# A change to a kernel

A Trainium2 kernel in raw Bass. Each change is traced through the code before it is run; then its result is given, and at the end why.

## The inputs

From the reference program:

~~~python
kernel_name = 'mk_perceiver_d1_seqx_r8_c0bf85'
~~~

The reference program's inputs, by name, type and shape:

~~~text
x: float32 [32, 64, 128]
ctx_1024: float32 [32, 1601, 128]
L0_xattn_Wq: float32 [128, 1024]
L0_xattn_bq: float32 [1024]
L0_xattn_Wk: float32 [128, 1024]
L0_xattn_bk: float32 [1024]
L0_xattn_Wv: float32 [128, 1024]
L0_xattn_bv: float32 [1024]
L0_xattn_Wo: float32 [1024, 128]
L0_xattn_bo: float32 [128]
L0_attn_time_maa_k: float32 [1, 1, 128]
L0_attn_time_maa_v: float32 [1, 1, 128]
L0_attn_time_maa_r: float32 [1, 1, 128]
L0_attn_time_maa_g: float32 [1, 1, 128]
L0_attn_time_decay: float32 [16, 1]
L0_attn_time_faaaa: float32 [16, 1]
L0_attn_Wr: float32 [128, 128]
L0_attn_Wk: float32 [128, 128]
L0_attn_Wv: float32 [128, 128]
L0_attn_Wg: float32 [128, 128]
L0_attn_Wo: float32 [128, 128]
L0_attn_ln_w: float32 [128]
L0_attn_ln_b: float32 [128]
L0_ffn_W_fc: float32 [512, 128]
L0_ffn_ln_w: float32 [512]
L0_ffn_ln_b: float32 [512]
L0_ffn_W_proj: float32 [128, 512]
~~~

## The kernel

This version passes the check below. Parts that the changes do not touch are left out, as marked.

~~~python
from contextlib import ExitStack
import numpy as np
import concourse.bass as bass
from concourse import mybir
F32 = mybir.dt.float32
F32R = mybir.dt.float32r
ALU = mybir.AluOpType
ACT = mybir.ActivationFunctionType
X = mybir.AxisListType.X
P = 128
B, T, D = 32, 64, 128
NT = B * T // P
H, DK = 16, 64
HP = H // 2
RH, RN = 16, 8
HG = 4
NGR = RH // HG
FH = 512
NK = FH // P
SCALE = DK ** -0.5
GT = 2
NG = NT // GT
GTOK = GT * P
GB = GTOK // T
LN_EPS = 1e-5
GN_EPS = 1e-5 * 64
GAMMA_EPS = 1e-6
LN_X, LN_HIDDEN, LN_RWKV, LN_FFN = range(4)
K_V_Q = (1, 2, 0)
NCT = 4
MASKED = -3.0e38
DECAY_CAP = 1e30
COL_BQ, COL_BK, COL_MAA, COL_GNW, COL_GNB, COL_LNW, COL_LNB, COL_BV, NCOL = 0, 8, 16, 20, 21, 22, 26, 30, 38
C_ID, C_CEN, C_AVG, C_ONES, C_CAUSAL, C_EXP, C_LOWER, C_DIAG, C_HEADM, C_GNEPS, NCONST = (
    0, 128, 256, 384, 512, 576, 640, 704, 768, 772, 773)
def shape_constants():
    c = np.zeros((P, NCONST), np.float32)
    i = np.arange(P)
    t = np.arange(T)
    same = (i[:, None] // RN == i[None, :] // RN).astype(np.float32) / RN
    c[:, C_ID:C_CEN] = np.eye(P)
    c[:, C_CEN:C_AVG] = np.eye(P) - same
    c[:, C_AVG:C_ONES] = same
    c[:, C_ONES:C_CAUSAL] = 1.0 / (FH * D)
    c[:, C_CAUSAL:C_EXP] = np.where(t[None, :] > (i % T)[:, None], MASKED, 0.0)
    c[:, C_EXP:C_LOWER] = np.maximum(t[None, :] - (i % T)[:, None] - 1, 0)
    c[:, C_LOWER:C_DIAG] = t[None, :] > (i % T)[:, None]
    c[:, C_DIAG:C_HEADM] = t[None, :] == (i % T)[:, None]
    c[:, C_GNEPS] = GN_EPS
    c[:, C_HEADM:C_GNEPS] = (i[:, None] // RN) % HG == np.arange(HG)[None, :]
    return c
class Engine:
    def __init__(self, engine):
        self.engine, self.met = engine, {}
    def wait_ge(self, sem, count):
        if self.met.get(id(sem), 0) < count:
            self.met[id(sem)] = count
            self.engine.wait_ge(sem, count)
class Ring:
    def __init__(self, *banks):
        self.banks, self.emptied, self.n = banks, {}, 0
    def take(self, sem, count):
        i = self.banks[self.n % len(self.banks)]
        before = self.emptied.get(i)
        self.emptied[i] = (sem, count)
        self.n += 1
        return i, before
    def reserve(self, sem, count):
        i, before = self.take(sem, count)
        return i, before or (sem, 0)
    def ahead(self):
        return self.emptied.get(self.banks[self.n % len(self.banks)])
    def align(self):
        if self.n % len(self.banks) == len(self.banks) - 1:
            self.n += 1
def build_block(nc, x, ctxT, w_q, w_k, w_v, w_o, b_o, dec_u, cols, w_rwkv, w_fc, w_proj, consts, out):
    with ExitStack() as stack:
        def sb(name, shape, dt=F32):
            return stack.enter_context(nc.sbuf_tensor(name, shape, dt))
        def sem(name):
            return stack.enter_context(nc.semaphore(name))
# ... lines 82 to 84 left out
        cT = sb("cT", [P, NCT, GTOK])
        w_raw = sb("w_raw", [P, 3, H * DK])
        w_hi = sb("w_hi", [P, 3, H * DK], F32R)
        w_lo = sb("w_lo", [P, 3, H * DK], F32R)
        wo_hi, wo_lo = (sb(n, [P, HP, D], F32R) for n in ("wo_hi", "wo_lo"))
        bo_bc = sb("bo_bc", [P, D])
# ... lines 91 to 110 left out
        mixed = sb("mixed", [P, 4, GTOK])
        r_exp = w_raw[:, 0, :].rearrange("p (b m i) -> p b m i", m=HG, i=T)
        attw = w_raw[:, 1:3, :].rearrange("p a n -> p (a n)").rearrange("p (g s n) -> p g s n", g=NGR, s=GT)
        kT_sb = sb("kT_sb", [P, 2, GTOK])
        v_own = sb("v_own", [P, 2, GT, HG * (D + RN)])
# ... lines 116 to 120 left out
        wfc_raw, wpr_raw = h_tok[:, 0, :], h_tok[:, 1, :]
        hT = sb("hT", [P, NK, GTOK])
        diag = hT[:, 0:2, :].rearrange("p k (h i) -> p (k h) i", i=T)
        ternary = hT[:, 2:4, :].rearrange("p k n -> p (k n)")
        ln_stat = sb("ln_stat", [P, 4, GT, 6])
        ln_mv = sb("ln_mv", [P, 4, 2, GT, 2])
        ln_var, ln_rstd = (sb(n, [P, 4, 2, GT]) for n in ("ln_var", "ln_rstd"))
        ln_off = ln_var
        minus_half = sb("minus_half", [P, GT])
        psum = stack.enter_context(nc.psum_tensor("bank", [P, 8, 512], F32))
        bank = [psum[:, i, :] for i in range(8)]
        ident = const[:, C_ID:C_ID + P]
        centre = const[:, C_CEN:C_CEN + P]
        average = const[:, C_AVG:C_AVG + P]
        by_batch = lambda v: v[:, 0:GTOK].rearrange("p (b n) -> p b n", b=2)
        half_of = lambda c, par: par ^ (c & 1)
        flat = lambda v: v.rearrange("p t d -> p (t d)")
        def y_of(g):
            b = at["mixval", g, 0]
            return psum[:, b:b + 2, 0:GT * T]
        group_of = lambda g: x_tok[:, g * GT:(g + 1) * GT, :]
        xs_now = lambda g: xs[:, g % 2, :, 1:]
        ld_x, ld_c = ([sem(f"ld_{n}{i}") for i in range(4)] for n in ("x", "ctx"))
        ld_w = [[sem(f"ld_w{m}{half}") for half in range(2)] for m in "qkv"]
        ld_ident, ld_const, ld_col, ld_bo, ld_wo, ld_decu, ld_wrk, ld_fc, ld_proj = (
            sem("ld_" + n) for n in ("ident", "const", "col", "bo", "wo", "decu", "wrk", "fc", "proj"))
        xparts = ((0, 1), (1, 2), (2, 4), (4, NG))
        part_of = lambda g: next(i for i, (a, b) in enumerate(xparts) if a <= g < b)
        stored = sem("stored")
        w_hi_ok, w_lo_ok = sem("w_hi_ok"), sem("w_lo_ok")
        decay_exp, decay_neg, decay_pow, decay_low, decay_diag, decay_ok = (
            sem("decay_" + n) for n in ("exp", "neg", "pow", "low", "diag", "ok"))
        tern_abs, tern_mean, tern_thr, tern_below, tern_ok = (
            sem("tern_" + n) for n in ("abs", "mean", "thr", "below", "ok"))
        zero_ok, half_ok, zeros_ok = sem("zero_ok"), sem("half_ok"), sem("zeros_ok")
        x_normed, x_turned, xT_hi_ok, xT_lo_ok, cT_hi_ok, cT_lo_ok, bo_added = (
            sem(n) for n in ("x_normed", "x_turned", "xT_hi_ok", "xT_lo_ok", "cT_hi_ok", "cT_lo_ok", "bo_added"))
        qk_mm, qk_ok, v_mm, v_ok, scores_mm, masked, maxed, lessened, exped, summed, inverted, normed = (
            sem(n) for n in ("qk_mm", "qk_ok", "v_mm", "v_ok", "scores_mm", "masked", "maxed", "lessened", "exped",
                             "summed", "inverted", "normed"))
        probs_turned, probsT_ok, values_mm, values_ok, values_lo_ok, output_mm, out_kept, out_turned, x1_ok = (
            sem(n) for n in ("probs_turned", "probsT_ok", "values_mm", "values_ok", "values_lo_ok", "output_mm",
                             "out_kept", "out_turned", "x1_ok"))
        wo_hi_ok, wo_lo_ok = sem("wo_hi_ok"), sem("wo_lo_ok")
        x2_normed, x2_turned, xs_ok, xx_ok, mix_ok, kv_mm, kv_ok, rg_mm, r_ok, gate_ok = (
            sem(n) for n in ("x2_normed", "x2_turned", "xs_ok", "xx_ok", "mix_ok", "kv_mm", "kv_ok", "rg_mm", "r_ok",
                             "gate_ok"))
        attend_mm, decayed, mixval_mm, squared, var_mm, logged, root_ok = (
            sem(n) for n in ("attend_mm", "decayed", "mixval_mm", "squared", "var_mm", "logged", "root_ok"))
        gn_scaled, gated, rwkv_mm, x2_ok = (sem(n) for n in ("gn_scaled", "gated", "rwkv_mm", "x2_ok"))
        centre_mm, centred = sem("centre_mm"), sem("centred")
        bias_rows, value_bias_mm, bo_ok = sem("bias_rows"), sem("value_bias_mm"), sem("bo_ok")
        x3_normed, x3_turned, x3_hi_ok, x3_lo_ok, fc_mm, gelu_ok, fcT_mm, hT_ok, ffn_mm, bias_added, x3_ok = (
            sem(n) for n in ("x3_normed", "x3_turned", "x3_hi_ok", "x3_lo_ok", "fc_mm", "gelu_ok", "fcT_mm",
                             "hT_ok", "ffn_mm", "bias_added", "x3_ok"))
        wpr_scaled, wpr_mean, wpr_ok, bias_mm, bias_ok = (
            sem(n) for n in ("wpr_scaled", "wpr_mean", "wpr_ok", "bias_mm", "bias_ok"))
        ln_tiles, ln_mean, ln_eps, ln_ready, ln_shift, ln_offset = (
            [sem(f"ln_{what}{n}") for n in range(4)]
            for what in ("tiles", "mean", "eps", "ready", "shift", "offset"))
        banks = Ring(*range(8))
        at = {}
        def tensor(engine):
            pe = Engine(engine)
            def take(ring, key, freed, count):
                at[key], before = ring.take(freed, count)
                if before:
                    pe.wait_ge(*before)
                return bank[at[key]]
            def reserve(key, freed, count):
                at[key], before = banks.reserve(freed, count)
                return before
            def room():
                before = banks.ahead()
                if before:
                    pe.wait_ge(*before)
            def turn_tiles(b, src, turned):
                for j in range(GT):
                    if j == GT - 1:
                        room()
                    mm = engine.transpose(b[:, j * P:(j + 1) * P], src[:, j, :], ident)
                mm.then_inc(turned, 1)
            def zeros():
                pe.wait_ge(zeros_ok, 1)
                for _ in range(4):
                    engine.matmul(bank[7][:, 0:GTOK], zT[:, 0:P], zT[:, :], start=True, stop=True)
            def turn_x(g):
                b = take(banks, ("x", g), xT_lo_ok, g + 1)
                pe.wait_ge(ld_ident, 16)
                pe.wait_ge(x_normed, g + 1)
                turn_tiles(b, xn_tok[:, 0, :, :], x_turned)
            def project_qk(g, which, n):
                i = 8 * g + 4 * (1 - which) + n
                b = take(banks, ("qk", i), qk_ok, i + 1)
                hi, lo = ((xT_hi, xT_lo), (cT_hi, cT_lo))[which]
                part = (4, 0)[which] + n // 2 + 1
                pe.wait_ge(w_hi_ok, part)
                pe.wait_ge((xT_hi_ok, cT_hi_ok)[which], g + 1)
                for j in range(2):
                    w = slice((2 * n + j) * P, (2 * n + j + 1) * P)
                    o = b[:, j * GTOK:(j + 1) * GTOK]
                    engine.matmul(o, w_hi[:, which, w], hi[:, g % 2, :], start=True, stop=False)
                    pe.wait_ge(w_lo_ok, part)
                    engine.matmul(o, w_lo[:, which, w], hi[:, g % 2, :], start=False, stop=False)
                    pe.wait_ge((xT_lo_ok, cT_lo_ok)[which], g + 1)
                    if j == 1:
                        room()
                    mm = engine.matmul(o, w_hi[:, which, w], lo[:, g % 2, :], start=False, stop=True)
                mm.then_inc(qk_mm, 1)
            def project_v(g, n):
                i = 4 * g + n
                b = take(banks, ("v", i), v_ok, i + 1)
                tok = slice(n // 2 * P, (n // 2 + 1) * P)
                w = slice(n % 2 * 512, n % 2 * 512 + 512)
                part = 2 + n % 2 + 1
                pe.wait_ge(w_hi_ok, part)
                pe.wait_ge(cT_hi_ok, g + 1)
                engine.matmul(b[:, :], cT_hi[:, g % 2, tok], w_hi[:, 2, w], start=True, stop=False)
                pe.wait_ge(w_lo_ok, part)
                engine.matmul(b[:, :], cT_hi[:, g % 2, tok], w_lo[:, 2, w], start=False, stop=False)
                pe.wait_ge(cT_lo_ok, g + 1)
                room()
                engine.matmul(b[:, :], cT_lo[:, g % 2, tok], w_hi[:, 2, w], start=False, stop=True).then_inc(v_mm, 1)
            def scores(t, n):
                g, tt = t // GT, t % GT
                if n == 0:
                    free = [reserve(("scores", t, odd), masked, 2 * t + odd + 1) for odd in range(2)]
                pe.wait_ge(qk_ok, 8 * g + 4 + n + 1)
                for b in range(2):
                    for odd, par in ((0, 0), (0, 1), (1, 0), (1, 1)):
                        c = 2 * n + odd
                        dk = slice(par * DK, par * DK + DK)
                        queries = slice(half_of(c, par) * T, half_of(c, par) * T + T)
                        tok = slice(tt * P + b * T, tt * P + b * T + T)
                        if n == 0:
                            pe.wait_ge(*free[odd])
                        if n == 3 and b == odd == par == 1:
                            room()
                        mm = engine.matmul(bank[at["scores", t, odd]][queries, (2 * n + b) * T:(2 * n + b + 1) * T],
                                           q_sb[dk, g % 2, c, tok], k_sb[dk, g % 2, c, tok], start=True, stop=True)
                if n == 3:
                    mm.then_inc(scores_mm, 1)
            def turn_probs(t, n):
                b = take(banks, ("probs", t, n), probsT_ok, 2 * t + n + 1)
                pe.wait_ge(normed, t + 1)
                for k in range(4):
                    if k == 1:
                        pe.wait_ge(v_ok, 4 * (t // GT) + 2 * (t % GT) + n + 1)
                    if k == 3:
                        room()
                    mm = engine.transpose(b[:, k * P:(k + 1) * P],
                                          e_sb[:, t % 2, 4 * n + k, :, :].rearrange("p b k -> p (b k)"), ident)
                mm.then_inc(probs_turned, 1)
            def values(t, n):
# ... lines 275 to 279 left out
                for c in (2 * n, 2 * n + 1):
                    for b, par in ((0, 0), (1, 1), (0, 1), (1, 0)):
                        keys = slice(b * T, b * T + T)
                        h = 2 * c + par
                        if n == 0:
                            pe.wait_ge(*free[b])
                        if c == HP - 1 and (b, par) == (1, 0):
                            room()
                        mm = engine.matmul(bank[at["values", t, b]][par * DK:par * DK + DK, c * T:(c + 1) * T],
# ... lines 289 to 305 left out
            def turn_output(g):
                b = take(banks, ("turned", g), x1_ok, 2 * g + 2)
                pe.wait_ge(out_kept, g + 1)
                for j in range(GT):
                    if j == GT - 1:
                        room()
                    mm = engine.transpose(b[:, j * P:(j + 1) * P], oT[:, j * P:(j + 1) * P], ident)
                mm.then_inc(out_turned, 1)
            def turn_2(g):
                b = take(banks, ("x2", g), mix_ok, 4 * g + 4)
                pe.wait_ge(x2_normed, g + 1)
                turn_tiles(b, xn_tok[:, 1, :, :], x2_turned)
# ... lines 318 to 330 left out
            def rwkv_rg(g):
                b = take(banks, ("rg", g), gate_ok, g + 1)
                pe.wait_ge(ld_wrk, 16)
                pe.wait_ge(mix_ok, 4 * g + 3)
                engine.matmul(b[:, 0:GTOK], wrk[:, 0, :], mixed[:, 2, :], start=True, stop=True)
                pe.wait_ge(mix_ok, 4 * g + 4)
                engine.matmul(b[:, GTOK:2 * GTOK], wrk[:, 3, :], mixed[:, 3, :], start=True,
                              stop=True).then_inc(rg_mm, 1)
            def attend(g):
# ... lines 340 to 342 left out
                for tt in range(GT):
                    for n in range(NGR):
                        for par in range(2):
                            ch, seq = slice(32 * n, 32 * n + 32), 2 * tt + par
                            if tt == par == 0:
                                pe.wait_ge(*free[n])
                            if tt == GT - 1 and n == NGR - 1 and par == 1:
                                room()
                            mm = engine.matmul(
# ... lines 352 to 355 left out
            def mix_values(g):
                banks.align()
                free = [reserve(("mixval", g, par), gated, g + 1) for par in range(2)]
                for tt in range(GT):
                    for m in range(HG):
                        for n in range(NGR):
                            for par in range(2):
                                rows = slice(par * T, par * T + T)
                                if tt == m == 0:
                                    pe.wait_ge(decayed, 4 * g + n + 1)
                                    pe.wait_ge(*free[par])
                                if tt == GT - 1 and m == HG - 1 and n == NGR - 1 and par == 1:
                                    room()
                                mm = engine.matmul(
# ... lines 370 to 374 left out
            def variance(g):
                b = take(banks, ("var", g), logged, g + 1)
                pe.wait_ge(ld_const, 16)
                pe.wait_ge(squared, g + 1)
                engine.matmul(b[:, 0:GTOK], average, sq[:, :], start=True, stop=True).then_inc(var_mm, 1)
            def centre_v():
                b = take(banks, "centre", centred, 1)
                pe.wait_ge(ld_const, 16)
                pe.wait_ge(ld_wrk, 16)
                engine.matmul(b[:, 0:D], wrk[:, 2, :], centre, start=True, stop=True).then_inc(centre_mm, 1)
            def rwkv_out(g):
                b = take(banks, ("rwkv", g), x2_ok, g + 1)
                pe.wait_ge(gated, g + 1)
                for j in range(GT):
                    if j == GT - 1:
                        room()
                    mm = engine.matmul(b[:, j * D:(j + 1) * D], zT[:, j * P:(j + 1) * P], wrk[:, 4, :], start=True,
                                       stop=True)
                mm.then_inc(rwkv_mm, 1)
            def turn_3(g):
                b = take(banks, ("x3", g), x3_lo_ok, g + 1)
                pe.wait_ge(x3_normed, g + 1)
                turn_tiles(b, xn_tok[:, 2, :, :], x3_turned)
            def fc(g, j):
                b = take(banks, ("fc", g, j), gelu_ok, 2 * g + j + 1)
                pe.wait_ge(x3_lo_ok, g + 1)
                pe.wait_ge(tern_ok, 1)
                tok = slice(j * P, (j + 1) * P)
                engine.matmul(b[:, :], x3_lo[:, tok], wfc_t[:, :], start=True, stop=False)
                room()
                engine.matmul(b[:, :], x3_hi[:, tok], wfc_t[:, :], start=False, stop=True).then_inc(fc_mm, 1)
            def fc_channels(g, half):
                b = take(banks, ("fcT", g, half), hT_ok, 2 * g + half + 1)
                pe.wait_ge(x3_lo_ok, g + 1)
                pe.wait_ge(tern_ok, 1)
                for kk in range(2):
                    w = slice((2 * half + kk) * P, (2 * half + kk + 1) * P)
                    o = b[:, kk * GTOK:(kk + 1) * GTOK]
                    engine.matmul(o, wfc_t[:, w], x3_lo[:, :], start=True, stop=False)
# ... lines 414 to 417 left out
            def ffn_out(g):
                b = take(banks, ("ffn", g), x3_ok, g + 1)
                pe.wait_ge(wpr_ok, 1)
                for j in range(GT):
                    for k in range(NK):
                        pe.wait_ge(hT_ok, 2 * g + k // 2 + 1)
                        if j == GT - 1 and k == NK - 1:
                            room()
                        mm = engine.matmul(b[:, j * D:(j + 1) * D], hT[:, k, j * P:(j + 1) * P], wpr_c[:, k, :],
                                           start=(k == 0), stop=(k == NK - 1))
                mm.then_inc(ffn_mm, 1)
            def output_mean():
                b = take(banks, "wpr_mean", wpr_ok, 1)
                pe.wait_ge(ld_const, 16)
                pe.wait_ge(wpr_scaled, 1)
                for k in range(NK):
                    mm = engine.matmul(b[:, 0:D], const[:, C_ONES:C_ONES + P], wpr_c[:, k, :], start=(k == 0),
                                       stop=(k == NK - 1))
                mm.then_inc(wpr_mean, 1)
            def output_bias():
                b = take(banks, "ffn_bias", bias_ok, 1)
                pe.wait_ge(tern_ok, 2)
                pe.wait_ge(ld_col, 16)
                for k in range(NK):
                    mm = engine.matmul(b[:, 0:D], col[:, COL_LNB + k:COL_LNB + k + 1].to_broadcast([P, P]),
                                       wpr_t[:, k, :], start=(k == 0), stop=(k == NK - 1))
                mm.then_inc(bias_mm, 1)
            def value_bias():
                b = take(banks, "value_bias", bo_ok, 1)
                pe.wait_ge(ld_const, 16)
                pe.wait_ge(bias_rows, HP)
                engine.matmul(b[:, 0:D], const[:, C_ONES:C_ONES + P], sq[:, 0:D], start=True,
                              stop=True).then_inc(value_bias_mm, 1)
            def mean_abs(i):
                b = take(banks, ("mean", i), tern_thr, 2 * i + 2)
                pe.wait_ge(ld_const, 16)
                pe.wait_ge(tern_abs, i + 1)
                engine.matmul(b[:, 0:1], const[:, C_ONES:C_ONES + P], gamma[:, 3 * i:3 * i + 1], start=True,
                              stop=True).then_inc(tern_mean, 1)
# ... lines 457 to 779 left out
            variance(6)
            mix_values(7)
            rwkv_out(6)
            variance(7)
            fc(5, 0)
            ffn_out(4)
            fc_channels(5, 0)
            rwkv_out(7)
            fc_channels(5, 1)
            fc(5, 1)
            turn_3(6)
            ffn_out(5)
            fc_channels(6, 0)
            fc_channels(6, 1)
            fc(6, 0)
            fc(6, 1)
            turn_3(7)
            ffn_out(6)
            fc_channels(7, 0)
            fc(7, 0)
            fc(7, 1)
            fc_channels(7, 1)
            ffn_out(7)
        def scalar(engine):
            act = Engine(engine)
            def split_w(i):
                m, half = K_V_Q[i // 2], slice(i % 2 * 512, i % 2 * 512 + 512)
                act.wait_ge(ld_w[m][i % 2], 16)
                engine.activation(w_hi[:, m, half], w_raw[:, m, half], ACT.Copy).then_inc(w_hi_ok, 1)
            def split_c(g):
                act.wait_ge(ld_c[part_of(g)], 16)
                act.wait_ge(qk_mm, 8 * (g - 2) + 4)
                act.wait_ge(v_mm, 4 * (g - 2) + 4)
                engine.activation(cT_hi[:, g % 2, :], cT[:, g % NCT, :], ACT.Copy).then_inc(cT_hi_ok, 1)
            def split_x(g):
                act.wait_ge(x_turned, g + 1)
                act.wait_ge(qk_mm, 8 * (g - 2) + 8)
                engine.activation(xT_hi[:, g % 2, :], bank[at["x", g]][:, 0:GTOK], ACT.Copy).then_inc(xT_hi_ok, 1)
            def project(g, which, n):
                i = 8 * g + 4 * (1 - which) + n
                dst = (q_sb, k_sb)[which]
                bias = (COL_BQ, COL_BK)[which] + 2 * n
                act.wait_ge(ld_col, 16)
                act.wait_ge(qk_mm, i + 1)
                act.wait_ge(scores_mm, 2 * g - 2)
                for j in range(2):
                    done = engine.activation(dst[:, g % 2, 2 * n + j, :],
                                             bank[at["qk", i]][:, j * GTOK:(j + 1) * GTOK], ACT.Identity,
                                             bias=col[:, bias + j:bias + j + 1])
                done.then_inc(qk_ok, 1)
            def apply(n, g, dst, done):
                act.wait_ge(ln_offset[n], g + 1)
                for j in range(GT):
                    op = engine.activation(dst[:, j, :], x_tok[:, GT * g + j, :], ACT.Identity,
                                           bias=ln_off[:, n, g % 2, j:j + 1], scale=ln_rstd[:, n, g % 2, j:j + 1])
                op.then_inc(done, 1)
            def apply_x(g):
                act.wait_ge(x_turned, g)
                apply(LN_X, g, xn_tok[:, 0, :, :], x_normed)
            def apply_2(g):
                act.wait_ge(x2_turned, g)
                apply(LN_RWKV, g, xn_tok[:, 1, :, :], x2_normed)
            def apply_3(g):
                act.wait_ge(x3_turned, g)
                apply(LN_FFN, g, xn_tok[:, 2, :, :], x3_normed)
            def exponent(t):
                act.wait_ge(lessened, t + 1)
                act.wait_ge(probs_turned, 2 * t - 2)
                engine.activation(e_sb[:, t % 2, :, :, :], s_sb[:, t % 2, :, :, :], ACT.Exp,
                                  scale=SCALE).then_inc(exped, 1)
            def probs(t, n):
                act.wait_ge(probs_turned, 2 * t + n + 1)
                act.wait_ge(values_mm, t - 1)
                if t == 1:
                    act.wait_ge(bias_rows, HP)
                    act.wait_ge(wo_lo_ok, 1)
                engine.activation(pT_sb[:, t % 2, 4 * n:4 * n + 4, :].rearrange("p c q -> p (c q)"),
                                  bank[at["probs", t, n]][:, :], ACT.Copy).then_inc(probsT_ok, 1)
            def value(t):
                act.wait_ge(values_mm, t + 1)
                act.wait_ge(output_mm, t // GT)
                for b in range(2):
                    tok = slice(t % GT * P + b * T, t % GT * P + b * T + T)
                    engine.activation(o_hi[:, :, tok], bank[at["values", t, b]][:, :].rearrange("p (c q) -> p c q", c=HP),
                                      ACT.Copy).then_inc(values_ok, 1)
            def keep_output(g):
                act.wait_ge(output_mm, g + 1)
                act.wait_ge(out_turned, g)
                engine.activation(oT[:, :], bank[at["output", g]][:, 0:GTOK], ACT.Copy).then_inc(out_kept, 1)
            def split_wo():
                act.wait_ge(ld_wo, 16)
                engine.activation(wo_hi[:, :, :].rearrange("p c n -> p (c n)"), wo_raw, ACT.Copy).then_inc(wo_hi_ok, 1)
            def shifted(g):
                act.wait_ge(x2_turned, g + 1)
                act.wait_ge(xx_ok, g - 1)
                engine.activation(xs_now(g), bank[at["x2", g]][:, 0:GTOK].rearrange("p (b t) -> p b t", t=T),
                                  ACT.Copy).then_inc(xs_ok, 1)
            def receptance(g):
                act.wait_ge(w_lo_ok, 6)
                act.wait_ge(ld_const, 16)
                act.wait_ge(rg_mm, g + 1)
                act.wait_ge(attend_mm, g)
                for m in range(HG):
                    done = engine.activation(
                        r_exp[:, :, m, :], bank[at["rg", g]][:, 0:GTOK].rearrange("p (b i) -> p b i", i=T), ACT.Copy,
                        scale=const[:, C_HEADM + m:C_HEADM + m + 1])
                done.then_inc(r_ok, 1)
            def gate(g):
                act.wait_ge(rg_mm, g + 1)
                act.wait_ge(r_ok, g + 1)
                act.wait_ge(gated, g - 1)
                engine.activation(g_sb[:, g % 2, :], bank[at["rg", g]][:, GTOK:2 * GTOK], ACT.Gelu).then_inc(gate_ok, 1)
            def exp_and_log():
                engine.preload_act_table_set("natural_log_exp_and_others")
            def squares(g):
                act.wait_ge(value_bias_mm, 1)
                act.wait_ge(mixval_mm, g + 1)
                act.wait_ge(var_mm, g)
                engine.activation(by_batch(sq), y_of(g), ACT.Square).then_inc(squared, 1)
            def root(g):
                act.wait_ge(ld_const, 16)
                act.wait_ge(var_mm, g + 1)
                act.wait_ge(root_ok, g)
                engine.activation(gn_log[:, :], bank[at["var", g]][:, 0:GTOK], ACT.Ln,
                                  bias=const[:, C_GNEPS:C_GNEPS + 1]).then_inc(logged, 1)
                act.wait_ge(logged, g + 1)
                act.wait_ge(gn_scaled, g)
                engine.activation(gn_rstd[:, :], gn_log[:, :], ACT.Exp, scale=-0.5).then_inc(root_ok, 1)
            def split_3(g):
                act.wait_ge(x3_turned, g + 1)
                act.wait_ge(fc_mm, 2 * g)
                act.wait_ge(fcT_mm, 2 * g)
                engine.activation(x3_hi[:, :], bank[at["x3", g]][:, 0:GTOK], ACT.Copy).then_inc(x3_hi_ok, 1)
            def gelu(g, j):
                act.wait_ge(fc_mm, 2 * g + j + 1)
                act.wait_ge(tern_ok, 2)
                act.wait_ge(ln_tiles[LN_HIDDEN], 2 * g)
                engine.activation(h_tok[:, j, :], bank[at["fc", g, j]][:, :], ACT.Gelu).then_inc(gelu_ok, 1)
            def gelu_channels(g, half):
                act.wait_ge(fcT_mm, 2 * g + half + 1)
                act.wait_ge(ffn_mm, g)
                act.wait_ge(decay_ok, 2)
                act.wait_ge(tern_ok, 2)
                engine.activation(hT[:, 2 * half:2 * half + 2, :].rearrange("p k n -> p (k n)"),
                                  bank[at["fcT", g, half]][:, :], ACT.Gelu).then_inc(hT_ok, 1)
            def centre_v():
                act.wait_ge(centre_mm, 1)
                engine.activation(wv_c[:, :], bank[at["centre"]][:, 0:D], ACT.Copy).then_inc(centred, 1)
            def decay_rate():
                act.wait_ge(ld_decu, 16)
                engine.activation(decu_bc[:, 0:RH], decu_bc[:, 0:RH], ACT.Exp).then_inc(decay_exp, 1)
            def decay_powers(half):
                act.wait_ge(ld_const, 16)
                act.wait_ge(decay_neg, 1)
                for h in range(half * RH // 2, (half + 1) * RH // 2):
                    engine.activation(wmatT[:, h, :], const[:, C_EXP:C_EXP + T], ACT.Exp,
                                      scale=decu_bc[:, h:h + 1]).then_inc(decay_pow, 1)
            def mean_abs(i):
                raw, landed = ((wfc_raw, ld_fc), (wpr_raw, ld_proj))[i]
                act.wait_ge(landed, 16)
                act.wait_ge(tern_ok, i)
                engine.activation(ternary[:, :], raw[:, :], ACT.Abs,
                                  accum_out=gamma[:, 3 * i:3 * i + 1]).then_inc(tern_abs, 1)
# ... lines 943 to 1203 left out
            apply_3(6)
            gelu_channels(5, 0)
            gelu_channels(5, 1)
            gelu(5, 1)
            split_3(6)
            apply_3(7)
            gelu_channels(6, 0)
            gelu_channels(6, 1)
            gelu(6, 0)
            split_3(7)
            gelu(6, 1)
            gelu_channels(7, 0)
            gelu(7, 0)
            gelu(7, 1)
            gelu_channels(7, 1)
        def vector(engine):
            dve = Engine(engine)
            def stats(n, g, tiles):
                dve.wait_ge(ln_mean[n], GT * g)
                for j, tile in enumerate(tiles):
                    engine.bn_stats(ln_stat[:, n, j, :], tile).then_inc(ln_tiles[n], 1)
                for j in range(GT):
                    dve.wait_ge(ln_tiles[n], GT * g + j + 1)
                    engine.bn_aggr(ln_mv[:, n, g % 2, j, :], ln_stat[:, n, j, :]).then_inc(ln_mean[n], 1)
            tiles_of = lambda v: [v[:, j, :] for j in range(GT)]
            def split_w(i):
                m, half = K_V_Q[i // 2], slice(i % 2 * 512, i % 2 * 512 + 512)
                dve.wait_ge(w_hi_ok, i + 1)
                engine.tensor_tensor(w_lo[:, m, half], w_raw[:, m, half], w_hi[:, m, half].bitcast(F32),
                                     ALU.subtract).then_inc(w_lo_ok, 1)
            def stats_x(g):
                dve.wait_ge(ld_x[part_of(g)], 16)
                dve.wait_ge(x_normed, g - 1)
                stats(LN_X, g, tiles_of(group_of(g)))
            def split_x(g):
                dve.wait_ge(xT_hi_ok, g + 1)
                engine.tensor_tensor(xT_lo[:, g % 2, :], bank[at["x", g]][:, 0:GTOK], xT_hi[:, g % 2, :].bitcast(F32),
                                     ALU.subtract).then_inc(xT_lo_ok, 1)
            def keep_v(g, n):
                i = 4 * g + n
                w = slice(n % 2 * 512, n % 2 * 512 + 512)
                dve.wait_ge(v_mm, i + 1)
                dve.wait_ge(values_mm, 2 * g - 2)
                engine.tensor_copy(v_sb[:, g % 2, n // 2, w], bank[at["v", i]][:, :]).then_inc(v_ok, 1)
            def mask(t):
                causal = const[:, C_CAUSAL:C_CAUSAL + T].unsqueeze(1).to_broadcast([P, HP, T]).rearrange(
                    "p (n b) k -> p n b k", b=2)
                pairs = lambda v: v.rearrange("p (n o) b k -> p n o b k", o=2)
                dve.wait_ge(ld_const, 16)
                dve.wait_ge(scores_mm, t + 1)
                dve.wait_ge(exped, t - 1)
                for odd in range(2):
                    engine.tensor_tensor(pairs(s_sb[:, t % 2, :, :, :])[:, :, odd, :, :],
                                         bank[at["scores", t, odd]][:, :].rearrange("p (n b k) -> p n b k", b=2, k=T),
                                         causal, ALU.add).then_inc(masked, 1)
            def top(t):
                dve.wait_ge(masked, 2 * t + 2)
                engine.tensor_reduce(s_max[:, t % 2, :, :], s_sb[:, t % 2, :, :, :], X, ALU.max).then_inc(maxed, 1)
            def total(t):
                dve.wait_ge(exped, t + 1)
                engine.tensor_reduce(s_sum[:, t % 2, :, :], e_sb[:, t % 2, :, :, :], X, ALU.add).then_inc(summed, 1)
            def inverse(t):
                dve.wait_ge(summed, t + 1)
                engine.reciprocal(s_rec[:, t % 2, :, :], s_sum[:, t % 2, :, :]).then_inc(inverted, 1)
            def value_lo(t):
                dve.wait_ge(output_mm, t // GT)
                for b in range(2):
                    tok = slice(t % GT * P + b * T, t % GT * P + b * T + T)
                    dve.wait_ge(values_ok, 2 * t + b + 1)
                    engine.tensor_tensor(o_lo[:, :, tok], bank[at["values", t, b]][:, :].rearrange("p (c q) -> p c q", c=HP),
                                         o_hi[:, :, tok].bitcast(F32), ALU.subtract).then_inc(values_lo_ok, 1)
            def add_output(t):
                g, j = t // GT, t % GT
                dve.wait_ge(out_turned, g + 1)
                dve.wait_ge(bo_added, g + 1)
                engine.tensor_tensor(x_tok[:, t, :], bank[at["turned", g]][:, j * D:(j + 1) * D], x_tok[:, t, :],
                                     ALU.add).then_inc(x1_ok, 1)
            def stats_2(g):
                dve.wait_ge(x1_ok, 2 * g + 2)
                dve.wait_ge(x2_normed, g - 1)
                stats(LN_RWKV, g, tiles_of(group_of(g)))
            def mix(g, m):
                dve.wait_ge(xx_ok, g + 1)
                dve.wait_ge(kv_mm, g)
                dve.wait_ge(rg_mm, g)
                engine.scalar_tensor_tensor(
                    out=mixed[:, m, :].rearrange("p (b t) -> p b t", t=T), in0=xx[:, :, :],
                    scalar=col[:, COL_MAA + m:COL_MAA + m + 1],
                    in1=bank[at["x2", g]][:, 0:GTOK].rearrange("p (b t) -> p b t", t=T), op0=ALU.mult,
                    op1=ALU.add).then_inc(mix_ok, 1)
            def kv(g):
                dve.wait_ge(kv_mm, g + 1)
                dve.wait_ge(mixval_mm, g - 1)
                dve.wait_ge(zero_ok, 2)
                b = bank[at["kv", g]]
                engine.tensor_copy(kT_sb[:, g % 2, :], b[:, 0:GTOK])
                for j in range(GT):
                    own = v_own[:, g % 2, j, :].rearrange("p (m q) -> p m q", m=HG)[:, :, 0:D]
                    op = engine.tensor_copy(own.rearrange("p m (n k) -> p m n k", n=NGR)[:, :, :, 0:RN],
                                            b[:, GTOK + j * D:GTOK + (j + 1) * D].rearrange(
                                                "p (n m c) -> p m n c", n=NGR, m=HG))
                op.then_inc(kv_ok, 1)
            def decay(g, n):
                dve.wait_ge(w_lo_ok, 6)
                dve.wait_ge(decay_ok, 2)
                dve.wait_ge(attend_mm, g + 1)
                dve.wait_ge(mixval_mm, g)
                engine.tensor_tensor(
                    attw[:, n, :, :], bank[at["attend", g, n]][:, :].rearrange("p (s n) -> p s n", s=GT),
                    wmatT[:, HG * n:HG * n + HG, :].rearrange("p h i -> p (h i)").unsqueeze(1)
                    .to_broadcast([P, GT, HG * T]), ALU.mult).then_inc(decayed, 1)
            def group_norm(g):
                dve.wait_ge(mixval_mm, g + 1)
                dve.wait_ge(root_ok, g + 1)
                y = y_of(g)
                engine.scalar_tensor_tensor(out=y, in0=y, scalar=col[:, COL_GNW:COL_GNW + 1],
                                            in1=by_batch(gn_rstd), op0=ALU.mult, op1=ALU.mult).then_inc(gn_scaled, 1)
                dve.wait_ge(gn_scaled, g + 1)
                dve.wait_ge(squared, g + 1)
                dve.wait_ge(gate_ok, g + 1)
                dve.wait_ge(rwkv_mm, g)
                for j in range(GT):
                    op = engine.scalar_tensor_tensor(
                        out=zT[:, j * P:(j + 1) * P].rearrange("p (b i) -> p b i", i=T), in0=y[:, :, j * T:(j + 1) * T],
                        scalar=col[:, COL_GNB:COL_GNB + 1],
                        in1=g_sb[:, g % 2, j * P:(j + 1) * P].rearrange("p (b i) -> p b i", i=T), op0=ALU.add, op1=ALU.mult)
                op.then_inc(gated, 1)
            def add_rwkv(g):
                dve.wait_ge(rwkv_mm, g + 1)
                engine.tensor_tensor(flat(group_of(g)), flat(group_of(g)), bank[at["rwkv", g]][:, 0:GTOK],
                                     ALU.add).then_inc(x2_ok, 1)
            def stats_3(g):
                dve.wait_ge(x2_ok, g + 1)
                dve.wait_ge(x3_normed, g - 1)
                stats(LN_FFN, g, tiles_of(group_of(g)))
            def split_3(g):
                dve.wait_ge(x3_hi_ok, g + 1)
                engine.tensor_tensor(x3_lo[:, :], bank[at["x3", g]][:, 0:GTOK], x3_hi[:, :].bitcast(F32),
                                     ALU.subtract).then_inc(x3_lo_ok, 1)
            def stats_h(g):
                dve.wait_ge(gelu_ok, 2 * g + 2)
                dve.wait_ge(x3_ok, g - 1)
                stats(LN_HIDDEN, g, tiles_of(h_tok))
            def add_ffn(g):
                dve.wait_ge(ffn_mm, g + 1)
                dve.wait_ge(bias_added, g + 1)
                dve.wait_ge(ln_ready[LN_HIDDEN], g + 1)
                for j in range(GT):
                    op = engine.scalar_tensor_tensor(
                        out=x_tok[:, GT * g + j, :], in0=bank[at["ffn", g]][:, j * D:(j + 1) * D],
                        scalar=ln_rstd[:, LN_HIDDEN, g % 2, j:j + 1], in1=x_tok[:, GT * g + j, :], op0=ALU.mult,
                        op1=ALU.add)
                op.then_inc(x3_ok, 1)
            def scale_weights():
                dve.wait_ge(tern_ok, 2)
                dve.wait_ge(ld_col, 16)
                for k in range(NK):
                    op = engine.tensor_scalar(wpr_c[:, k, :], wpr_t[:, k, :], col[:, COL_LNW + k:COL_LNW + k + 1], None,
                                              ALU.mult)
                op.then_inc(wpr_scaled, 1)
            def centre_weights():
                dve.wait_ge(wpr_scaled, 1)
                dve.wait_ge(wpr_mean, 1)
                for k in range(NK):
                    op = engine.scalar_tensor_tensor(out=wpr_c[:, k, :], in0=bank[at["wpr_mean"]][:, 0:D],
                                                     scalar=-float(D), in1=wpr_c[:, k, :], op0=ALU.mult, op1=ALU.add)
                op.then_inc(wpr_ok, 1)
            def value_rows():
                dve.wait_ge(ld_wo, 16)
                dve.wait_ge(ld_col, 16)
                engine.tensor_scalar(sq[:, 0:D], wo_raw[:, 0:D], col[:, COL_BV:COL_BV + 1], None,
                                     ALU.mult).then_inc(bias_rows, 1)
                for c in range(1, HP):
                    dve.wait_ge(bias_rows, c)
                    engine.scalar_tensor_tensor(out=sq[:, 0:D], in0=wo_raw[:, c * D:(c + 1) * D], scalar=col[:, COL_BV + c:COL_BV + c + 1],
                                                in1=sq[:, 0:D], op0=ALU.mult, op1=ALU.add).then_inc(bias_rows, 1)
            def value_bias():
                dve.wait_ge(ld_bo, 16)
                dve.wait_ge(value_bias_mm, 1)
                engine.scalar_tensor_tensor(out=bo_bc[:, :], in0=bank[at["value_bias"]][:, 0:D], scalar=float(FH * D),
                                            in1=bo_bc[:, :], op0=ALU.mult, op1=ALU.add).then_inc(bo_ok, 1)
            def bias_row():
                dve.wait_ge(bias_mm, 1)
                engine.tensor_copy(ffn_bias[:, :], bank[at["ffn_bias"]][:, 0:D]).then_inc(bias_ok, 1)
            def ternarise(i):
# ... lines 1389 to 1400 left out
                engine.scalar_tensor_tensor(out=dst, in0=raw, scalar=gamma[:, 3 * i + 1:3 * i + 2],
                                            in1=ternary[:, :], op0=ALU.is_gt, op1=ALU.subtract).then_inc(tern_ok, 1)
            engine.memset(zT[:, :], 0.0).then_inc(zeros_ok, 1)
            stats_x(0)
# ... lines 1405 to 1669 left out
        def gpsimd(engine):
            pool = Engine(engine)
            def split_c(g):
                pool.wait_ge(cT_hi_ok, g + 1)
                pool.wait_ge(v_mm, 4 * (g - 2) + 4)
                engine.tensor_tensor(cT_lo[:, g % 2, :], cT[:, g % NCT, :],
                                     cT_hi[:, g % 2, :].bitcast(F32), ALU.subtract).then_inc(cT_lo_ok, 1)
            def split_wo():
                pool.wait_ge(wo_hi_ok, 1)
                engine.tensor_tensor(wo_lo[:, :, :].rearrange("p c n -> p (c n)"), wo_raw,
                                     wo_hi[:, :, :].rearrange("p c n -> p (c n)").bitcast(F32),
                                     ALU.subtract).then_inc(wo_lo_ok, 1)
            def add_bo(g):
                pool.wait_ge(bo_ok, 1)
                pool.wait_ge(x_normed, g + 1)
                engine.tensor_tensor(group_of(g), group_of(g), bo_bc[:, :].unsqueeze(1).to_broadcast([P, GT, D]),
                                     ALU.add).then_inc(bo_added, 1)
# ... lines 1687 to 1702 left out
            def add_bias(g):
                pool.wait_ge(bias_ok, 1)
                pool.wait_ge(x3_normed, g + 1)
                engine.tensor_tensor(group_of(g), group_of(g), ffn_bias[:, :].unsqueeze(1).to_broadcast([P, GT, D]),
                                     ALU.add).then_inc(bias_added, 1)
            def less_max(t):
                pool.wait_ge(maxed, t + 1)
                engine.tensor_tensor(s_sb[:, t % 2, :, :, :], s_sb[:, t % 2, :, :, :],
                                     s_max[:, t % 2, :, :].unsqueeze(3).to_broadcast([P, HP, 2, T]),
                                     ALU.subtract).then_inc(lessened, 1)
            def normalise(t):
                pool.wait_ge(inverted, t + 1)
                engine.tensor_tensor(e_sb[:, t % 2, :, :, :], e_sb[:, t % 2, :, :, :],
                                     s_rec[:, t % 2, :, :].unsqueeze(3).to_broadcast([P, HP, 2, T]),
                                     ALU.mult).then_inc(normed, 1)
            def shift(g):
                pool.wait_ge(zero_ok, 1)
                pool.wait_ge(xs_ok, g + 1)
                pool.wait_ge(mix_ok, 4 * g)
                engine.tensor_tensor(xx[:, :, :], xs[:, g % 2, :, 0:T], xs_now(g), ALU.subtract).then_inc(xx_ok, 1)
            def decay_rate():
                pool.wait_ge(decay_exp, 1)
                engine.tensor_scalar(decu_bc[:, 0:RH], decu_bc[:, 0:RH], DECAY_CAP, -1.0, ALU.min,
                                     ALU.mult).then_inc(decay_neg, 1)
            def decay_matrix(i):
                part = slice(i * RH // 2, (i + 1) * RH // 2)
                heads = lambda c: const[:, c:c + T].unsqueeze(1).to_broadcast([P, RH // 2, T])
                pool.wait_ge(decay_pow, RH // 2 * (i + 1))
                engine.tensor_tensor(wmatT[:, part, :], wmatT[:, part, :], heads(C_LOWER),
                                     ALU.mult).then_inc(decay_low, 1)
                pool.wait_ge(ld_const, 16)
                pool.wait_ge(ld_decu, 16)
                pool.wait_ge(decay_ok, i)
                engine.tensor_tensor(diag[:, :, :], heads(C_DIAG),
                                     decu_bc[:, RH:2 * RH][:, part].unsqueeze(2).to_broadcast([P, RH // 2, T]),
                                     ALU.mult).then_inc(decay_diag, 1)
                pool.wait_ge(decay_low, i + 1)
                pool.wait_ge(decay_diag, i + 1)
                engine.tensor_tensor(wmatT[:, part, :], wmatT[:, part, :], diag[:, :, :],
                                     ALU.add).then_inc(decay_ok, 1)
            engine.memset(xs[:, :, :, 0:1], 0.0).then_inc(zero_ok, 1)
# ... lines 1744 to 1828 left out
            add_bo(7)
            shift(6)
            rstd(LN_FFN, 4)
            rstd(LN_RWKV, 7)
            shift(7)
            rstd(LN_HIDDEN, 3)
            rstd(LN_FFN, 5)
            rstd(LN_FFN, 6)
            add_bias(4)
            add_bias(5)
            rstd(LN_HIDDEN, 4)
            rstd(LN_FFN, 7)
            add_bias(6)
            rstd(LN_HIDDEN, 5)
            add_bias(7)
            rstd(LN_HIDDEN, 6)
            rstd(LN_HIDDEN, 7)
        def sync(engine):
            sp = Engine(engine)
            def load_x(i):
                a, b = xparts[i]
                engine.dma_start(flat(x_tok[:, a * GT:b * GT, :]), x[:, a * GTOK:b * GTOK]).then_inc(ld_x[i], 16)
            def load_c(i):
                a, b = xparts[i]
                engine.dma_start(cT[:, a % NCT:(b - 1) % NCT + 1, :].rearrange("p g n -> p (g n)"), ctxT[:, a * GTOK:b * GTOK]).then_inc(ld_c[i], 16)
            def load_w(m, w, half):
                part = slice(half * 512, half * 512 + 512)
                engine.dma_start(w_raw[:, m, part], w[:, part]).then_inc(ld_w[m][half], 16)
            load_c(0)
            load_w(1, w_k, 0)
            load_w(1, w_k, 1)
            engine.dma_start(col[:, :], cols).then_inc(ld_col, 16)
            engine.dma_start(const[:, :C_CEN], consts[:, :C_CEN]).then_inc(ld_ident, 16)
            load_w(2, w_v, 0)
            load_w(2, w_v, 1)
            load_w(0, w_q, 0)
            load_w(0, w_q, 1)
            load_c(1)
            load_x(1)
            engine.dma_start(const[:, C_CEN:], consts[:, C_CEN:]).then_inc(ld_const, 16)
            load_x(2)
            load_c(2)
            engine.dma_start(wo_raw, w_o).then_inc(ld_wo, 16)
            engine.dma_start(bo_bc[:, :], b_o[0:1, :].to_broadcast([P, D])).then_inc(ld_bo, 16)
            engine.dma_start(wfc_raw[:, :], w_fc).then_inc(ld_fc, 16)
            engine.dma_start(wpr_raw[:, :], w_proj).then_inc(ld_proj, 16)
            engine.dma_start(decu_bc[:, :], dec_u[0:1, :].to_broadcast([P, 2 * RH])).then_inc(ld_decu, 16)
            engine.dma_start(wrk[:, :, :].rearrange("p a n -> p (a n)"), w_rwkv).then_inc(ld_wrk, 16)
            load_x(3)
            sp.wait_ge(cT_lo_ok, NCT)
            load_c(3)
            for g in range(NG):
                sp.wait_ge(x3_ok, g + 1)
                engine.dma_start(out[:, g * GTOK:(g + 1) * GTOK], flat(group_of(g))).then_inc(stored, 16)
# ... lines 1883 to 1889 left out
def kernel(**inputs):
    import concourse.bacc as bacc
    from concourse.bass_utils import run_bass_kernel_spmd
    a = {k: np.asarray(v) for k, v in inputs.items()}
    n = lambda k: a["L0_" + k]
    lines = lambda m: np.ascontiguousarray(m)
    x = lines(a["x"].reshape(NT, P, D).transpose(1, 0, 2).reshape(P, NT * D))
    ctxT = lines(a["ctx_1024"][:, :T, :].reshape(B * T, D).T)
    chunks = lambda m, k: lines(m.reshape(k, P, -1).transpose(1, 0, 2).reshape(P, -1))
    cols = lines(np.concatenate(
        [n("xattn_bq").reshape(HP, P), n("xattn_bk").reshape(HP, P)]
# ... lines 1901 to 1915 left out
    for name, v in feeds.items():
        v = lines(v)
        arrays[f"in_{name}"] = v
        args.append(nc.dram_tensor(f"in_{name}", v.shape, mybir.dt.from_np(v.dtype), kind="ExternalInput").ap())
    args.append(nc.dram_tensor("out_tok", (P, NT * D), F32, kind="ExternalOutput").ap())
    build_block(nc, *args)
    r = run_bass_kernel_spmd(nc, [arrays], core_ids=[0])
    got = r.results[0]["out_tok"]
    return lines(got.reshape(P, NT, D).transpose(1, 0, 2).reshape(B, T, D))
~~~

## The check

Each version is built for the chip and then run in the instruction-level simulator with its race detector on. The run must end, and the outputs must be finite and agree with the reference within bounds. A version can fail by a data race, a semaphore race, a deadlock, NaN or inf, wrong values, a read of memory that it has not written, or a refusal by the build. The simulator fills memory that was never written with NaN and refuses most reads of bytes that still belong to an earlier tile.

## Change 1, to the kernel above

~~~diff
--- before.py
+++ after.py
@@ -49,6 +49,9 @@
     c[:, C_GNEPS] = GN_EPS
     c[:, C_HEADM:C_GNEPS] = (i[:, None] // RN) % HG == np.arange(HG)[None, :]
     return c
+def pieces(i):
+    a = i % 2 * 512
+    return (slice(a, a + 256), slice(a + 256, a + 512)) if i == 0 else (slice(a, a + 512),)
 class Engine:
     def __init__(self, engine):
         self.engine, self.met = engine, {}
@@ -144,6 +147,8 @@
         ld_w = [[sem(f"ld_w{m}{half}") for half in range(2)] for m in "qkv"]
         ld_ident, ld_const, ld_col, ld_bo, ld_wo, ld_decu, ld_wrk, ld_fc, ld_proj = (
             sem("ld_" + n) for n in ("ident", "const", "col", "bo", "wo", "decu", "wrk", "fc", "proj"))
+        ld_first = sem("ld_first")
+        landed = lambda i, n: ld_first if i == 0 and n == 0 else ld_w[K_V_Q[i // 2]][i % 2]
         xparts = ((0, 1), (1, 2), (2, 4), (4, NG))
         part_of = lambda g: next(i for i, (a, b) in enumerate(xparts) if a <= g < b)
         stored = sem("stored")
@@ -213,7 +218,7 @@
                 i = 8 * g + 4 * (1 - which) + n
                 b = take(banks, ("qk", i), qk_ok, i + 1)
                 hi, lo = ((xT_hi, xT_lo), (cT_hi, cT_lo))[which]
-                part = (4, 0)[which] + n // 2 + 1
+                part = n // 2 + 6 if which == 0 else (1, 2, 3, 3)[n]
                 pe.wait_ge(w_hi_ok, part)
                 pe.wait_ge((xT_hi_ok, cT_hi_ok)[which], g + 1)
                 for j in range(2):
@@ -232,7 +237,7 @@
                 b = take(banks, ("v", i), v_ok, i + 1)
                 tok = slice(n // 2 * P, (n // 2 + 1) * P)
                 w = slice(n % 2 * 512, n % 2 * 512 + 512)
-                part = 2 + n % 2 + 1
+                part = 3 + n % 2 + 1
                 pe.wait_ge(w_hi_ok, part)
                 pe.wait_ge(cT_hi_ok, g + 1)
                 engine.matmul(b[:, :], cT_hi[:, g % 2, tok], w_hi[:, 2, w], start=True, stop=False)
@@ -803,9 +808,10 @@
         def scalar(engine):
             act = Engine(engine)
             def split_w(i):
-                m, half = K_V_Q[i // 2], slice(i % 2 * 512, i % 2 * 512 + 512)
-                act.wait_ge(ld_w[m][i % 2], 16)
-                engine.activation(w_hi[:, m, half], w_raw[:, m, half], ACT.Copy).then_inc(w_hi_ok, 1)
+                m = K_V_Q[i // 2]
+                for n, part in enumerate(pieces(i)):
+                    act.wait_ge(landed(i, n), 16)
+                    engine.activation(w_hi[:, m, part], w_raw[:, m, part], ACT.Copy).then_inc(w_hi_ok, 1)
             def split_c(g):
                 act.wait_ge(ld_c[part_of(g)], 16)
                 act.wait_ge(qk_mm, 8 * (g - 2) + 4)
@@ -875,7 +881,7 @@
                 engine.activation(xs_now(g), bank[at["x2", g]][:, 0:GTOK].rearrange("p (b t) -> p b t", t=T),
                                   ACT.Copy).then_inc(xs_ok, 1)
             def receptance(g):
-                act.wait_ge(w_lo_ok, 6)
+                act.wait_ge(w_lo_ok, 7)
                 act.wait_ge(ld_const, 16)
                 act.wait_ge(rg_mm, g + 1)
                 act.wait_ge(attend_mm, g)
@@ -1227,10 +1233,11 @@
                     engine.bn_aggr(ln_mv[:, n, g % 2, j, :], ln_stat[:, n, j, :]).then_inc(ln_mean[n], 1)
             tiles_of = lambda v: [v[:, j, :] for j in range(GT)]
             def split_w(i):
-                m, half = K_V_Q[i // 2], slice(i % 2 * 512, i % 2 * 512 + 512)
-                dve.wait_ge(w_hi_ok, i + 1)
-                engine.tensor_tensor(w_lo[:, m, half], w_raw[:, m, half], w_hi[:, m, half].bitcast(F32),
-                                     ALU.subtract).then_inc(w_lo_ok, 1)
+                m = K_V_Q[i // 2]
+                for n, part in enumerate(pieces(i)):
+                    dve.wait_ge(w_hi_ok, i + 2 if i else n + 1)
+                    engine.tensor_tensor(w_lo[:, m, part], w_raw[:, m, part], w_hi[:, m, part].bitcast(F32),
+                                         ALU.subtract).then_inc(w_lo_ok, 1)
             def stats_x(g):
                 dve.wait_ge(ld_x[part_of(g)], 16)
                 dve.wait_ge(x_normed, g - 1)
@@ -1304,7 +1311,7 @@
                                                 "p (n m c) -> p m n c", n=NGR, m=HG))
                 op.then_inc(kv_ok, 1)
             def decay(g, n):
-                dve.wait_ge(w_lo_ok, 6)
+                dve.wait_ge(w_lo_ok, 7)
                 dve.wait_ge(decay_ok, 2)
                 dve.wait_ge(attend_mm, g + 1)
                 dve.wait_ge(mixval_mm, g)
@@ -1852,8 +1859,9 @@
                 a, b = xparts[i]
                 engine.dma_start(cT[:, a % NCT:(b - 1) % NCT + 1, :].rearrange("p g n -> p (g n)"), ctxT[:, a * GTOK:b * GTOK]).then_inc(ld_c[i], 16)
             def load_w(m, w, half):
-                part = slice(half * 512, half * 512 + 512)
-                engine.dma_start(w_raw[:, m, part], w[:, part]).then_inc(ld_w[m][half], 16)
+                i = 2 * K_V_Q.index(m) + half
+                for n, part in enumerate(pieces(i)):
+                    engine.dma_start(w_raw[:, m, part], w[:, part]).then_inc(landed(i, n), 16)
             load_c(0)
             load_w(1, w_k, 0)
             load_w(1, w_k, 1)
~~~

### Trace

1. The diff, hunk by hunk.
- `pieces(i)`: new module function. It returns two slices of 256 columns for i = 0, otherwise one slice of 512.
- Semaphores: `ld_first` is added, and `landed(i, n)` selects it or an `ld_w` entry.
- `project_qk`: the threshold `part` on `w_hi_ok` and `w_lo_ok` changes.
- `project_v`: `part` rises by one.
- ACT `split_w`: loops over pieces, touching `w_raw`, `w_hi`, `w_hi_ok`.
- `receptance`: the wait on `w_lo_ok` goes from 6 to 7.
- DVE `split_w`: loops over pieces, touching `w_lo`, `w_lo_ok`, with new waits on `w_hi_ok`.
- `decay`: the wait on `w_lo_ok` goes from 6 to 7.
- `load_w`: loops over pieces, with one DMA and one semaphore per piece.

2. `pieces`. For i = 0, a = 0, giving 0:256 and 256:512. For i = 1, a = 512, giving 512:1024. For i = 2 it gives 0:512, and for i = 5 it gives 512:1024. The pieces of i = 0 are disjoint and cover the old half exactly. No column of any 1024-column matrix is missing or written twice.

3. Does the DMA loop load the right matrix under the right index? `i = 2 * K_V_Q.index(m) + half` with `K_V_Q = (1, 2, 0)`: m = 1 gives 0 and 1, m = 2 gives 2 and 3, m = 0 gives 4 and 5. ACT inverts this with `m = K_V_Q[i // 2]`: 0 and 1 give 1, 2 and 3 give 2, 4 and 5 give 0. The source `w[:, part]` and destination `w_raw[:, m, part]` use the same slice. Both sides are 128 partitions by 256 fp32, with contiguous runs of 1 KiB. The mapping agrees.

4. Can two DMAs fill one semaphore between them? The Trainium skill's DMA page warns that two DMAs in flight on one semaphore can satisfy a wait before either has fully landed. `landed(0, 0)` is `ld_first`. `landed(0, 1)` is `ld_w[1][0]`, `landed(1, 0)` is `ld_w[1][1]`, then `ld_w[2][0]`, `ld_w[2][1]`, `ld_w[0][0]` and `ld_w[0][1]`. That makes seven DMAs on seven distinct semaphores, each raised once by 16 and waited for at 16. The warned case does not arise.

5. Name scope: ACT `mean_abs` has `raw, landed = (...)[i]`. Does that hide the lambda from `split_w`? The assignment is local to `mean_abs`, and `split_w` is a sibling function, so it resolves `landed` to the one in `build_block`. The loop variable `n` in the split functions is local as well. In `load_w`, `w` remains the DRAM argument, since the slice is called `part`. `pieces` is a module name, and no printed line rebinds it.

6. Semaphore total. Loads: 8 + 6 + 9 = 23; `stored` 24; w pair 26; decay 32; tern 37; zero, half and zeros 40; the x group 47; the qk group 59; probs 68; wo 70; x2 80; attend 87; gn 91; centre 93; bias 96; x3 107; wpr 112; the ln lists 136. The new one makes 137 on the printed lines, against the 256 on the core, of which some are reserved. The lines left out, such as 82 to 84, may carry more, and only one is added.

7. ACT counts. With calls in index order, `w_hi_ok` reaches 1 after k 0:256, 2 after k 256:512, 3 after k 512:1024, 4 after v low, 5 after v high, 6 after q low and 7 after q high. The ACT call list is left out; the old thresholds relied on the same index order, and the hunks do not edit it. Each activation waits for its own piece: ld_first covers 0:256, ld_w[1][0] covers 256:512. The output remains F32R from an fp32 SBUF source, a form legal for ACT.

8. DVE counts. `dve.wait_ge(w_hi_ok, i + 2 if i else n + 1)` parses as (i + 2) if i is nonzero, otherwise n + 1. For i = 0: 1, then 2. For i = 1: 3. For i = 3: 5. For i = 5: 7. These match step 7 piece for piece. One ACT stream makes all increments; the skill's PSUM page says engine-attached updates fire at instruction completion and the ACT queue is strict FIFO. Count k therefore implies that the k-th piece is written. The read of `w_raw` is covered too, because ACT waited for that piece's DMA before raising the count. `w_lo_ok` follows the same 1 to 7 order. The two neighbouring DVE instructions of i = 0 write disjoint columns and neither reads the other's output.

9. PE key projections. The columns are (2n + j)·128 for j = 0, 1. n = 0 reads 0:256 with part 1; n = 1 reads 256:512 with part 2; n = 2 reads 512:768 with part 3; n = 3 reads 768:1024 with part 3. Does j = 1 cross a piece? For n = 0, j = 1 reads 128:256, still inside the first. The `w_lo` wait uses the same part before `w_lo` is read. Thresholds 1, 2, 3, 3 are exact.

10. PE query projections: n = 0, 1 give 6 (q low, 0:512); n = 2, 3 give 7 (q high). The conditional covers `n // 2 + 6` only when which is 0, so the tuple is not indexed there. In `project_v`, n % 2 = 0 gives 4 (v low) and 1 gives 5 (v high). The matmul operands and the `start`/`stop` flags are unchanged, so PSUM accumulation within a bank is the same.

11. Reuse of `w_raw`. `r_exp` covers matrix 0 and is written by `receptance`; `attw` covers matrices 1 and 2 and is written by `decay`. At the old value 6, DVE's read of q high (the seventh piece) would not be covered. Both waits now ask for 7, which comes after the last DVE read, and that read follows the last ACT read through `w_hi_ok` 7. No load of `w_raw` remains outstanding by then, since all seven semaphores were waited for before the seventh count.

12. Could a wait become unreachable? The maxima asked are 7 on `w_hi_ok` and 7 on `w_lo_ok`, and both are produced. In terms of split calls, each new threshold needs the same call as before or, for key n = 0, only part of call 0. No wait moves behind later work. `Engine.met` drops only waits with a count already met on the same engine, and skipping part 1 after part 3 is sound for a counter that only rises.

13. Other consumers of `w_hi_ok` or `w_lo_ok`: every printed one is covered. Parts of the engine call lists and of `attend`, `values`, `output`, `rwkv_kv` and others are left out; nothing printed points to a stale constant there.

14. Weighing. The riskiest new access is the PE read of `w_lo[:, 1, 0:256]` at count 1. It is closed by `dve.wait_ge(w_hi_ok, ... n + 1)`, the separate `ld_first`, and `(1, 2, 3, 3)[n]`. The buffer reuse is closed by `wait_ge(w_lo_ok, 7)` in both places. No fault was found, so the forecast is that the version should pass.

Verdict before the run: it passes the check (chance of passing: 95 in 100).

### Result

The version passed the check. It also gave the right result on a Trainium2 chip.

## Why change 1 passed

A near version failed with a semaphore race:

~~~text
SemaphoreRace: Activation (I-3290) waits for semaphore $110 ld_wk0 >= 16, which can be met by SP (I-5392) (incremented it to 16) and also by SP (I-5393) (incremented it to 32): on hardware the wait may pass after either.
~~~

From that version to this one:

~~~diff
--- before.py
+++ after.py
@@ -148,4 +148,6 @@
         ld_ident, ld_const, ld_col, ld_bo, ld_wo, ld_decu, ld_wrk, ld_fc, ld_proj = (
             sem("ld_" + n) for n in ("ident", "const", "col", "bo", "wo", "decu", "wrk", "fc", "proj"))
+        ld_first = sem("ld_first")
+        landed = lambda i, n: ld_first if i == 0 and n == 0 else ld_w[K_V_Q[i // 2]][i % 2]
         xparts = ((0, 1), (1, 2), (2, 4), (4, NG))
         part_of = lambda g: next(i for i, (a, b) in enumerate(xparts) if a <= g < b)
@@ -807,7 +809,7 @@
             act = Engine(engine)
             def split_w(i):
-                m, half = K_V_Q[i // 2], i % 2
+                m = K_V_Q[i // 2]
                 for n, part in enumerate(pieces(i)):
-                    act.wait_ge(ld_w[m][half], 16 * (n + 1))
+                    act.wait_ge(landed(i, n), 16)
                     engine.activation(w_hi[:, m, part], w_raw[:, m, part], ACT.Copy).then_inc(w_hi_ok, 1)
             def split_c(g):
@@ -1858,6 +1860,7 @@
                 engine.dma_start(cT[:, a % NCT:(b - 1) % NCT + 1, :].rearrange("p g n -> p (g n)"), ctxT[:, a * GTOK:b * GTOK]).then_inc(ld_c[i], 16)
             def load_w(m, w, half):
-                for part in pieces(2 * K_V_Q.index(m) + half):
-                    engine.dma_start(w_raw[:, m, part], w[:, part]).then_inc(ld_w[m][half], 16)
+                i = 2 * K_V_Q.index(m) + half
+                for n, part in enumerate(pieces(i)):
+                    engine.dma_start(w_raw[:, m, part], w[:, part]).then_inc(landed(i, n), 16)
             load_c(0)
             load_w(1, w_k, 0)
~~~

The easiest place to break was the arrival of the two pieces of the first key-weight half. `pieces(0)` makes `load_w` issue two DMAs back to back, with no wait between them, and ACT must know which one has landed before it reads `w_raw[:, 1, 0:256]`.

The near version put both on `ld_w[m][half]` and waited for `16 * (n + 1)`. The message names ACT's wait for `ld_wk0 >= 16` and two SP increments, I-5392 to 16 and I-5393 to 32: either may meet it. The rule is on the DMA skill page as well: each transfer raises its semaphore in parts as up to 16 engines finish, so a transfer that is waited for by itself while another is in flight needs its own semaphore. A count of 16 could mix both pieces and leave the first partly stale.

Here `landed = lambda i, n: ld_first if i == 0 and n == 0 else ...` gives seven weight DMAs seven semaphores. `load_w` increments and ACT's `split_w` waits through the same lambda, each at 16.

The renumbering holds too: `w_hi_ok` and `w_lo_ok` run to 7, DVE waits `i + 2 if i else n + 1`, key projections use `(1, 2, 3, 3)[n]`, queries 6 and 7, values 4 and 5. `receptance` and `decay` wait for 7 before reusing `w_raw`.

The trace in hindsight. The forecast was right. Step 4 decided it: seven DMAs on seven semaphores, which rules out exactly the fault the near version had, two DMAs in flight on one semaphore. Steps 8 to 11 closed the shifted counts. Step 3 is false where it says of every load "Both sides are 128 partitions by 256 fp32, with contiguous runs of 1 KiB": that fits only the two pieces of i = 0; the other five move 512 fp32, runs of 2 KiB. Step 7 rested on left-out call lists for the order of `split_w`, and steps 6 and 13 on left-out lines for further semaphores and further users of the counts. The result settles these for the check, and the chip run gave the right values.

To carry over. When one DMA is split into pieces whose consumers start separately, check that each piece in flight has its own semaphore rather than multiples of 16 on a shared one, and recount every threshold on the counters that the extra piece shifts, including those that guard reuse of the buffer.
